# A change to a kernel

A Trainium2 kernel in raw Bass. Each change is traced through the code before it is run; then its result is given, and at the end why.

## The inputs

From the reference program:

~~~python
kernel_name = 'mk_xattn_ffn_d4_seqx_r8_f945d0'
~~~

The reference program's inputs, by name, type and shape:

~~~text
x: float32 [32, 128, 128]
ctx_768: float32 [32, 128, 96]
L0_xattn_Wv: float32 [64, 128]
L0_xattn_bv: float32 [64]
L0_xattn_Wt: float32 [64, 96]
L0_xattn_bt: float32 [64]
L0_ffn_router_w: float32 [8, 128]
L0_ffn_actor_w1: float32 [50, 128]
L0_ffn_actor_b1: float32 [50]
L0_ffn_actor_w2: float32 [6, 50]
L0_ffn_actor_b2: float32 [6]
L0_ffn_gate_w: float32 [8, 336, 128]
L0_ffn_up_w: float32 [8, 336, 128]
L0_ffn_down_w: float32 [8, 128, 336]
L1_xattn_Wq: float32 [128, 128]
L1_xattn_bq: float32 [128]
L1_xattn_Wk: float32 [96, 128]
L1_xattn_bk: float32 [128]
L1_xattn_Wv: float32 [96, 128]
L1_xattn_bv: float32 [128]
L1_ffn_Wr: float32 [128, 8]
L1_ffn_W1: float32 [8, 128, 512]
L1_ffn_W2: float32 [8, 512, 128]
L2_xattn_Wq: float32 [128, 128]
L2_xattn_bq: float32 [128]
L2_xattn_Wk: float32 [96, 128]
L2_xattn_bk: float32 [128]
L2_xattn_Wv: float32 [96, 128]
L2_xattn_bv: float32 [128]
L2_xattn_Wo: float32 [128, 128]
L2_xattn_bo: float32 [128]
L2_ffn_gate_W: float32 [8, 128]
L2_ffn_w1_e: float32 [8, 128, 512]
L2_ffn_w3_e: float32 [8, 128, 512]
L2_ffn_w2_e: float32 [8, 512, 128]
L2_ffn_w1_s: float32 [8, 128, 64]
L2_ffn_w3_s: float32 [8, 128, 64]
L2_ffn_w2_s: float32 [8, 64, 128]
L3_xattn_Wq: float32 [128, 128]
L3_xattn_bq: float32 [128]
L3_xattn_Wk: float32 [128, 96]
L3_xattn_bk: float32 [128]
L3_xattn_Wv: float32 [128, 96]
L3_xattn_bv: float32 [128]
L3_xattn_Wo: float32 [128, 128]
L3_xattn_bo: float32 [128]
L3_ffn_Wr: float32 [128, 8]
L3_ffn_br: float32 [8]
L3_ffn_W1: float32 [8, 128, 256]
L3_ffn_b1: float32 [8, 256]
L3_ffn_W2: float32 [8, 256, 128]
L3_ffn_b2: float32 [8, 128]
~~~

## The kernel

This version passes the check below. Parts that the changes do not touch are left out, as marked.

~~~python
from contextlib import ExitStack
import concourse.bass as bass
from concourse import mybir
ALU = mybir.AluOpType
ACT = mybir.ActivationFunctionType
AX = mybir.AxisListType
F32 = mybir.dt.float32
U32 = mybir.dt.uint32
P = 128
GROUPS = 8
T = 4
N = T * P
# ... lines 13 to 19 left out
LN_EPS, COS_EPS = 1e-5, 1e-8
# ... lines 21 to 34 left out
STEPS = GROUPS // 2
ROUNDS = [(1, 0), (1, 4), (2, 0), (2, 4), (3, 0), (3, 4)]
MAX_TILES = 40
LIST = STEPS * N
# ... lines 39 to 49 left out
ROUTED = [[(L, u, j) for j in range(MAX_TILES)] for u, (L, g0) in enumerate(ROUNDS)]
SHARED = [[(2, None, (g, t)) for g in range(g0, g0 + STEPS) for t in range(T)] for g0 in (0, 4)]
SEGMENTS = [ROUTED[0], ROUTED[1], SHARED[0], ROUTED[2], SHARED[1], ROUTED[3], ROUTED[4], ROUTED[5]]
TILES = [tile for segment in SEGMENTS for tile in segment]
FIRST = [sum(map(len, SEGMENTS[:k])) for k in range(len(SEGMENTS) + 1)]
ROUTED_NO = [sum(u is not None for _, u, _ in TILES[:n]) for n in range(len(TILES) + 1)]
GATED_NO = [sum(L == 2 for L, _, _ in TILES[:n]) for n in range(len(TILES) + 1)]
ROUND_END = [FIRST[k + 1] for k in (0, 1, 3, 5, 6, 7)]
# ... lines 58 to 64 stand in the diff
        self.per = [per] * units if isinstance(per, int) else list(per) + [0] * (units - len(per))
        self.base = [reps * sum(self.per[:L]) for L in range(units)]
    def at(self, layer, g, k):
        return g * self.per[layer] + (self.base[layer] + self.credit + k)
def build(nc, d, out):
    with ExitStack() as ctx:
# ... lines 71 to 74 left out
        def semaphore(name):
# ... lines 76 to 85 left out
        before = const[:, P + 4:P + 68].rearrange("p (e j) -> p e j", j=EXPERTS)
# ... lines 87 to 174 left out
        gate_back = sb("gate_back", [P, 2, T])
# ... lines 176 to 194 left out
        yg = ytmp
# ... lines 196 to 205 left out
        G, U, X = up[0:3]
# ... lines 207 to 223 left out
        proj_read = signal("proj_read", [4, 2, 2, 2])
        kv_read = signal("kv_read", [0, 1, 0, 0])
        kbd_done = signal("kbd_done", [0, 0, 1, 1])
# ... lines 227 to 234 left out
        xnT_done = norm_signals("xnT_done")
        x2T_done = signal("x2T_done", [1, 0, 1, 0])
# ... lines 237 to 251 left out
        aoT_done = signal("aoT_done", [0, 0, T, T])
        wo_done = signal("wo_done", [0, 0, 1, 1])
        bo_done = signal("bo_done", [0, 0, 1, 1])
        resid = signal("resid", 1)
        logits = signal("logits", 1)
        lg_done = signal("lg_done", 1)
# ... lines 258 to 278 left out
        rstep = signal("rstep", [0, 4, 4, 4])
# ... lines 280 to 282 left out
        gathered = [signal(f"gathered{s}", [0, 0, 16 * T, 16 * T, 16 * T]) for s in range(2)]
        cstep = signal("cstep", [0, 0, 1, 1, 1])
        combined = signal("combined", [0, 0, 1, 1, 1], 1)
        zeroed = semaphore("zeroed")
        xsT_psum, xsT_done = semaphore("xsT_psum"), semaphore("xsT_done")
        tile_g, tile_h = semaphore("tile_g"), semaphore("tile_h")
        tile_u, tile_t, tile_w = semaphore("tile_u"), semaphore("tile_t"), semaphore("tile_w")
# ... lines 290 to 295 left out
        def up_bank(L, i, which=0):
# ... lines 297 to 327 left out
        def around(S):
            n, r = divmod(S, PAIRS)
            group = lambda m: CHAIN[m] if 0 <= m < len(CHAIN) else None
            return group(n), group(n - 1), group(n + 1), r
# ... lines 332 to 341 left out
        def round_stored(eng, u):
            for r, stored in enumerate(y_stored):
                eng.wait_ge(stored, 16 * len(range(r, ROUTED_NO[ROUND_END[u]], RING)))
# ... lines 345 to 354 left out
        LN1, LN2 = 0, 1
        block = ctx.enter_context(nc.Block())
        @block.sync
        def _(sp):
# ... lines 359 to 417 left out
            def load_tile(n):
                L, u, j = TILES[n]
# ... lines 420 to 426 left out
            def load_weights(n):
                L, u, j = TILES[n]
# ... lines 429 to 482 left out
        def _(pe):
# ... lines 484 to 487 left out
            def transpose_norm(K, g, w):
                pe.wait_ge(xn_done[w].sem, xn_done[w].at(K, g, 1))
                rows, to = xn2 if K and w == LN2 else xn, D if K < 2 else X
                for t in range(T):
                    mm = pe.transpose(to[:, t * P:(t + 1) * P], rows[:, t, :], ident)
                mm.then_inc(xnT_psum[w].sem, 1)
# ... lines 494 to 507 left out
            def cosine_products(K, g):
                pe.wait_ge(proj_read.sem, proj_read.at(K, g, 4))
# ... lines 510 to 523 left out
            def scores1(g):
                pe.wait_ge(proj_read.sem, proj_read.at(1, g, 2))
# ... lines 526 to 540 left out
            def project_q(K, g):
                pe.wait_ge(xnT_done[LN1].sem, xnT_done[LN1].at(K, g, 1))
                pe.matmul(X[:, :], wq[:, K - 1, :], xnT[:, :], start=True, stop=True).then_inc(proj.sem, 1)
            def project_k(K, g):
                pe.wait_ge(proj_read.sem, proj_read.at(K, g, 1))
                pe.wait_ge(ctx2_loaded[g % 2], 16 * (CHAIN.index((K, g)) // 2 + 1))
                pe.matmul(X[:, :], wk[:, K - 1, :], ctxT2[:, g % 2, :], start=True, stop=True).then_inc(proj.sem, 1)
            def project_v(K, g):
                pe.wait_ge(kbd_done.sem, kbd_done.at(K, g, 1))
# ... lines 550 to 552 left out
            def scores(K, g, r):
                t = r // 2
                if r == 0:
                    pe.wait_ge(proj_read.sem, proj_read.at(K, g, 1))
                    pe.wait_ge(kbd_done.sem, kbd_done.at(K, g, 1))
# ... lines 558 to 564 left out
            def transpose_probs(K, g, r, i):
                q = 2 * r + i
                pe.wait_ge(exp_done.sem, exp_done.at(K, g, q + 1))
                pe.wait_ge(probT_done.sem, probT_done.at(K, g, q))
                for h in range(T):
                    mm = pe.transpose(B4[:, h, :], prob[:, q % 4, h, :], ident)
                mm.then_inc(probT_psum.sem, 1)
            def weigh_values(K, g, r):
                t = r // 2
                if r == 0:
                    pe.wait_ge(proj_read.sem, proj_read.at(K, g, 2))
                pe.wait_ge(probT_done.sem, probT_done.at(K, g, 2 * r + 2))
                if r % 2 == 0:
                    pe.wait_ge(ao_done.sem, ao_done.at(K, g, t))
                for i in range(2):
                    j = 2 * (r % 2) + i
                    cols = slice(32 * j, 32 * j + 32)
                    mm = pe.matmul(D[cols, :], va[:, g % 2, t, cols], probT[:, i, :, :].rearrange("p i q -> p (i q)"),
                                   start=True, stop=True)
                if r % 2:
                    mm.then_inc(av_done.sem, 1)
            def spread_sums(K, g, t):
                pe.wait_ge(rs_wide.sem, rs_wide.at(K, g, t + 1))
                pe.matmul(X[:, 0:P], rwide[:, t % 2, :], ident,
                          start=True, stop=True).then_inc(rs_psum.sem, 1)
            def project_out(K, g):
                pe.wait_ge(aoT_done.sem, aoT_done.at(K, g, T))
                for t in range(T):
                    mm = pe.matmul(X4[:, t, :], aoT[:, t * P:(t + 1) * P], wo[:, K - 2, :], start=True, stop=True)
                mm.then_inc(wo_done.sem, 1)
            def route(K, g):
                pe.wait_ge(xnT_done[LN2].sem, xnT_done[LN2].at(K, g, 1))
                if K == 2:
                    pe.wait_ge(x2T_done.sem, x2T_done.at(K, g, 1))
# ... lines 599 to 603 left out
            def places(K, g):
                pe.wait_ge(mask_done.sem, mask_done.at(K, g, 1))
                pe.sem_inc(alone, 1)
                to = D if K < 2 else X
                pe.matmul(to[:, 0:T * EXPERTS], earlier, mask[:, :, :].rearrange("p t e -> p (t e)"),
                          start=True, stop=True, skip_group_check=True)
                for t in range(T):
                    mm = pe.matmul(to[:, (t + 1) * EXPERTS:(T + 1) * EXPERTS].rearrange("p (u e) -> p u e", e=EXPERTS),
                                   ones[:, :], mask[:, t, :].unsqueeze(1).to_broadcast([P, T - t, EXPERTS]),
                                   start=False, stop=True, skip_group_check=True)
                mm.then_inc(place_psum.sem, 1)
# ... lines 615 to 648 left out
            def up_product(g, i):
                if i == 0:
                    pe.wait_ge(x2T_done.sem, x2T_done.at(0, g, 1))
# ... lines 652 to 676 left out
            def transpose_rows(n):
                r = ROUTED_NO[n]
                if n == 0 or TILES[n - 1][1] != TILES[n][1]:
# ... lines 680 to 685 left out
            def tile_up(n):
                L, u, j = TILES[n]
                w = weights_of(n)
                if u is None:
                    g, t = j
                    if t == 0:
                        pe.wait_ge(x2T_done.sem, x2T_done.at(2, g, 1))
                        pe.wait_ge(shared_loaded, 3 * 16)
                    rows = x2T[:, g % 4, t * P:(t + 1) * P]
                else:
                    r = ROUTED_NO[n]
                    pe.wait_ge(xsT_done, r + 1)
# ... lines 698 to 710 stand in the diff
                    mm.then_inc(tile_u, 1)
            def tile_down(n, turned):
                L, u, j = TILES[n]
                w = weights_of(n)
                pe.wait_ge(tile_h, n + 1)
                if n:
# ... lines 717 to 719 left out
                for c in range(HIDDEN[L] // P):
                    mm = pe.matmul(YT, hT[:, n % 2, c * P:(c + 1) * P],
                                   w[:, DOWN_AT[L] + c * P:DOWN_AT[L] + (c + 1) * P],
                                   start=(c == 0), stop=(c == HIDDEN[L] // P - 1))
                mm.then_inc(tile_y, 1)
            def tile_turns(turns):
                for down, rows, up_ in turns:
                    if down is not None:
                        tile_down(down, ROUTED_NO[down + DEPTH if rows is not None else
                                                  (up_ + 1 if up_ is not None else down + 1)])
                    if rows is not None and TILES[rows][1] is not None:
                        transpose_rows(rows)
                    if up_ is not None:
                        tile_up(up_)
            def step(g):
                if g < STEPS:
# ... lines 736 to 738 left out
                for turns, p in step_slots(g - STEPS):
                    tile_turns(turns)
                    pre(1, g, p)
            def slot(S):
                now, behind, ahead, r = around(S)
                last, _, _, rl = around(S - 1)
                first, second = slot_turns(S)
                if now:
# ... lines 747 to 807 stand in the diff
        @block.scalar
        def _(act):
            act.wait_ge(w_loaded, W0_DMAS)
            for K in (1, 2, 3):
                scale = float(P) ** -0.5 if K == 1 else float(HD) ** -0.5
                ins = act.activation(bqs[:, K - 1:K], bq[:, K - 1:K], ACT.Copy, scale=scale)
            ins.then_inc(started, 1)
            act.wait_ge(started, 2)
            def evacuate_norm(K, g, w):
                act.wait_ge(xnT_psum[w].sem, xnT_psum[w].at(K, g, 1))
                rows, out_ = (D, xnT) if K < 2 else (X, xnT2 if w == LN2 else xnT)
                act.activation(out_[:, :], rows[:, :], ACT.Copy).then_inc(xnT_done[w].sem, 1)
                if w == LN2 and K in (0, 2):
                    act.activation(x2T[:, g % 2 if K == 0 else g % 4, :], rows[:, :], ACT.Copy).then_inc(x2T_done.sem, 1)
            def read_projections(K, g):
                act.wait_ge(proj.sem, proj.at(K, g, 1))
                if K == 0:
                    act.activation(vT, D[0:HID0, :], ACT.Identity, bias=bv0[:, 0:1]).then_inc(proj_read.sem, 1)
                    act.activation(vsq, D[0:HID0, :], ACT.Square, bias=bv0[:, 0:1]).then_inc(proj_read.sem, 1)
                    act.wait_ge(proj.sem, proj.at(K, g, 2))
                    act.activation(tT, A[0:HID0, :], ACT.Copy).then_inc(proj_read.sem, 1)
                    act.activation(tsq, A[0:HID0, :], ACT.Square).then_inc(proj_read.sem, 1)
                    return
                act.activation(qT[:, 0, :], D[:, :], ACT.Identity, bias=bqs[:, K - 1:K], scale=float(P) ** -0.5)\
                    .then_inc(proj_read.sem, 1)
                act.wait_ge(proj.sem, proj.at(K, g, 2))
                act.activation(kT, A[:, :], ACT.Copy).then_inc(proj_read.sem, 1)
            def exponentials1(g):
                act.wait_ge(nmax_done.sem, nmax_done.at(1, g, 1))
                for t in range(T):
                    ins = act.activation(prob[:, 0, t, :], A4[:, t, :], ACT.Exp, bias=nmax[:, 0, t:t + 1],
                                         accum_out=sums[:, 0, t:t + 1])
                ins.then_inc(exp_done.sem, 1)
            def read_queries(K, g):
                act.wait_ge(proj.sem, proj.at(K, g, 1))
                act.activation(qT[:, g % 2, :], X[:, :], ACT.Identity, bias=bqs[:, K - 1:K], scale=float(HD) ** -0.5)\
                    .then_inc(proj_read.sem, 1)
            def spread_keys(K, g):
                act.wait_ge(proj.sem, proj.at(K, g, 2))
                for i in range(4):
                    ins = act.activation(kbd[:, g % 2, i, :], X[:, :], ACT.Copy, scale=head_mask[:, i:i + 1])
                ins.then_inc(kbd_done.sem, 1)
            def read_values(K, g):
                act.wait_ge(proj.sem, proj.at(K, g, 3))
                act.activation(va[:, g % 2, :, :], X4[:, :, :], ACT.Copy).then_inc(proj_read.sem, 1)
            def exponentials(K, g, r, i):
                q = 2 * r + i
                t, j = q // 4, q % 4
                act.wait_ge(nmax_done.sem, nmax_done.at(K, g, q + 1))
                for h in range(T):
                    ins = act.activation(prob[:, q % 4, h, :], scores_in[i][:, h, :], ACT.Exp, bias=nmax[:, i, h:h + 1],
                                         accum_out=sums[:, t % 2, T * j + h:T * j + h + 1])
                ins.then_inc(exp_done.sem, 1)
            def evacuate_probs(K, g, r, i):
                act.wait_ge(probT_psum.sem, probT_psum.at(K, g, 2 * r + i + 1))
                act.activation(probT[:, i, :, :], B4[:, :, :], ACT.Copy).then_inc(probT_done.sem, 1)
            def exp_logits(K, g):
                act.wait_ge(dl_done.sem, dl_done.at(K, g, 1))
                act.activation(ex[:, :, :], dl[:, :, :], ACT.Exp).then_inc(ex_done.sem, 1)
# ... lines 867 to 900 left out
            def tile_hidden(n):
                L = TILES[n][0]
                act.wait_ge(tile_g, n + 1)
                if L == 3:
                    for c in range(HIDDEN[L] // P):
                        ins = act.activation(hT[:, n % 2, c * P:(c + 1) * P], up_of(n)[:, c * P:(c + 1) * P], ACT.Relu,
                                             bias=weights_of(n)[:, B1_AT + c:B1_AT + c + 1])
                    ins.then_inc(tile_h, 1)
                elif L == 2:
                    act.activation(tg[:, n % 2, :], G[:, :], ACT.Tanh, scale=0.5).then_inc(tile_t, 1)
                else:
                    act.activation(hT[:, n % 2, :], up_of(n)[:, :], ACT.Relu).then_inc(tile_h, 1)
            def tile_turns(turns):
                for _, _, up_ in turns:
                    if up_ is not None:
                        tile_hidden(up_)
            def step(g):
                if g < STEPS:
                    for p in range(PRE_LEN[1]):
                        pre(1, g, p)
                    return
                for turns, p in step_slots(g - STEPS):
                    pre(1, g, p)
                    tile_turns(turns)
            def slot(S):
                now, behind, ahead, r = around(S)
                last, _, _, rl = around(S - 1)
                first, second = slot_turns(S)
                if last:
# ... lines 930 to 953 stand in the diff
        @block.vector
        def _(dve):
            dve.memset(ctxT2[C:C + 1, :, :], 1.0).then_inc(started, 1)
            dve.wait_ge(started, 2)
            dve.wait_ge(w_loaded, W0_DMAS)
# ... lines 959 to 961 left out
            def norm_moments(K, g, w):
                if w == LN1 and K == 1:
                    dve.wait_ge(x_added.sem, x_added.at(0, g, EXPERTS))
                if w == LN1 and K > 1:
                    dve.wait_ge(combined.sem, combined.at(K, g, 1))
                if w == LN2:
                    dve.wait_ge(resid.sem, resid.at(K, g, 1))
                dve.wait_ge(mom_done[w].sem, mom_done[w].at(K, g, 0))
                dve.sem_inc(alone, 1)
                for t in range(T):
                    ins = dve.bn_stats(stats[:, w, t, :], x[:, g, t, :])
                ins.then_inc(stats_done[w].sem, 1)
                dve.wait_ge(stats_done[w].sem, stats_done[w].at(K, g, 1))
                dve.sem_inc(alone, 1)
                for t in range(T):
                    ins = dve.bn_aggr(moments[:, w, t, :], stats[:, w, t, :])
                ins.then_inc(mom_done[w].sem, 1)
            def normalize(K, g, w):
                dve.wait_ge(rstd_done[w].sem, rstd_done[w].at(K, g, 1))
                rows = xn2 if K and w == LN2 else xn
                if K and w == LN2 and (K, g) != (1, 0):
                    dve.wait_ge(scattered.sem, scattered.at(K, g, 0))
                for t in range(T):
                    ins = dve.tensor_scalar(rows[:, t, :], x[:, g, t, :], moments[:, w, t, 0:1], rstd[:, w, t:t + 1],
                                            ALU.subtract, ALU.mult)
                ins.then_inc(xn_done[w].sem, 1)
            def cosine(K, g, p):
# ... lines 989 to 991 left out
                if p == 6:
                    dve.wait_ge(cos_psum.sem, cos_psum.at(K, g, 3))
                    for t in range(T):
                        ins = dve.tensor_scalar(rden[:, t, :], D4[:, t, :], norm[:, t:t + 1], 1.0 / COS_EPS,
                                                ALU.mult, ALU.min)
                    ins.then_inc(cos_dve.sem, 1)
                    dve.wait_ge(cos_dve.sem, cos_dve.at(K, g, 1))
                    dve.tensor_tensor(tmp[:, :, :], A4[:, :, :], rden, ALU.mult).then_inc(cos_dve.sem, 1)
                    dve.wait_ge(cos_dve.sem, cos_dve.at(K, g, 2))
                    dve.tensor_tensor(x[:, g, :, :], x[:, g, :, :], tmp[:, :, :], ALU.add).then_inc(resid.sem, 1)
# ... lines 1002 to 1014 left out
            def invert_sums(K, g, t):
                dve.wait_ge(exp_done.sem, exp_done.at(K, g, 4 * t + 4))
                dve.reciprocal(rsum[:, t % 2, :], sums[:, t % 2, :]).then_inc(rsum_done.sem, 1)
                dve.wait_ge(rsum_done.sem, rsum_done.at(K, g, t + 1))
                dve.tensor_copy(rwide[:, t % 2, :].rearrange("p (h d) -> p h d", d=HD),
                                rsum[:, t % 2, :].unsqueeze(2).to_broadcast([P, HEADS, HD])).then_inc(rs_wide.sem, 1)
            def pick_heads(K, g, t):
                dve.wait_ge(av_done.sem, av_done.at(K, g, t + 1))
                dve.tensor_tensor(ao[:, :, :], D4[:, :, :], head_mask.unsqueeze(2).to_broadcast([P, 4, P]),
                                  ALU.mult).then_inc(ao_done.sem, 1)
# ... lines 1025 to 1030 stand in the diff
            def add_attention(K, g):
                dve.wait_ge(wo_done.sem, wo_done.at(K, g, 1))
                dve.wait_ge(bo_done.sem, bo_done.at(K, g, 1))
                dve.tensor_tensor(x[:, g, :, :], x[:, g, :, :], X4[:, :, :], ALU.add).then_inc(resid.sem, 1)
            def add_attention1(K, g):
                dve.wait_ge(av_done.sem, av_done.at(K, g, 1))
                dve.reciprocal(rsum[:, 0, 0:T], sums[:, 0, 0:T]).then_inc(rsum_done.sem, 1)
                dve.wait_ge(rsum_done.sem, rsum_done.at(K, g, 1))
                dve.tensor_tensor(tmp[:, :, :], D4[:, :, :], rsum[:, 0, 0:T].unsqueeze(2).to_broadcast([P, T, P]),
                                  ALU.mult).then_inc(ao_done.sem, 1)
                dve.wait_ge(ao_done.sem, ao_done.at(K, g, 1))
                dve.tensor_tensor(x[:, g, :, :], x[:, g, :, :], tmp[:, :, :], ALU.add).then_inc(resid.sem, 1)
            def gate_start(K, g):
                dve.wait_ge(logits.sem, logits.at(K, g, 1))
                lgp = (B if K < 2 else X)[:, 0:T * EXPERTS].rearrange("p (t e) -> p t e", t=T)
                if K == 3:
                    dve.tensor_tensor(lg[:, :, :], lgp, br3[:, :].unsqueeze(1).to_broadcast([P, T, EXPERTS]),
                                      ALU.add).then_inc(lg_done.sem, 1)
                else:
                    dve.tensor_copy(lg[:, :, :], lgp).then_inc(lg_done.sem, 1)
                dve.wait_ge(lg_done.sem, lg_done.at(K, g, 1))
# ... lines 1052 to 1060 left out
            def find_k(K, g):
# ... lines 1062 to 1064 left out
                dve.scalar_tensor_tensor(out=al[:, :, :], in0=alp, scalar=0.5,
                                         in1=ab2[:, :].unsqueeze(1).to_broadcast(wide),
                                         op0=ALU.mult, op1=ALU.add).then_inc(gstep.sem, 1)
# ... lines 1068 to 1075 left out
                dve.scalar_tensor_tensor(out=al[:, :, :], in0=aeq[:, :, :], scalar=-64.0,
                                         in1=iota1.unsqueeze(1).to_broadcast(wide),
                                         op0=ALU.mult, op1=ALU.add).then_inc(gstep.sem, 1)
# ... lines 1079 to 1081 left out
                dve.scalar_tensor_tensor(out=wsel[:, :, :], in0=rank[:, :, :], scalar=-64.0,
                                         in1=kk[:, :].unsqueeze(2).to_broadcast([P, T, EXPERTS]),
                                         op0=ALU.add, op1=ALU.is_lt).then_inc(gstep.sem, 1)
            def gate_finish(K, g):
# ... lines 1086 to 1088 left out
                if K == 0:
                    dve.wait_ge(ex_done.sem, ex_done.at(K, g, 1))
                    dve.tensor_tensor(wsel[:, :, :], wsel[:, :, :], ex[:, :, :], ALU.mult).then_inc(gstep.sem, 1)
                else:
                    dve.wait_ge(ex_done.sem, ex_done.at(K, g, 1))
                    dve.scalar_tensor_tensor(out=wsel[:, :, :], in0=rank[:, :, :], scalar=2.0, in1=ex[:, :, :],
                                             op0=ALU.is_lt, op1=ALU.mult).then_inc(gstep.sem, 1)
# ... lines 1096 to 1101 left out
                dve.scalar_tensor_tensor(out=gstat[:, :, :] if K else gates[:, g % 2, :, :],
                                         in0=wsel[:, :, :], scalar=GATE_SCALE[K],
                                         in1=grec[:, :].unsqueeze(2).to_broadcast(wide),
                                         op0=ALU.mult, op1=ALU.mult).then_inc(gates_done.sem, 1)
            def rank_sum(K, g):
                dve.wait_ge(rank_pool.sem, rank_pool.at(K, g, 2))
                dve.tensor_reduce(rank[:, :, :].rearrange("p t e -> p (t e)"),
                                  gt[:, :, :, :].rearrange("p t e j -> p (t e) j"), AX.X, ALU.add)\
# ... lines 1110 to 1113 left out
            def find_rows(K, g):
                dve.wait_ge(place_psum.sem, place_psum.at(K, g, 1))
                wide, rows = [P, T, EXPERTS], D if K < 2 else X
                dve.tensor_tensor(place[:, :, :], rows[:, 0:T * EXPERTS].rearrange("p (t e) -> p t e", t=T),
                                  next_row[:, :].unsqueeze(1).to_broadcast(wide), ALU.add).then_inc(rstep.sem, 1)
                dve.wait_ge(rstep.sem, rstep.at(K, g, 1))
                dve.tensor_tensor(next_row[:, :], next_row[:, :], rows[:, T * EXPERTS:(T + 1) * EXPERTS], ALU.add)\
                    .then_inc(rstep.sem, 1)
                dve.wait_ge(gates_done.sem, gates_done.at(K, g, 1))
                for s in range(2):
                    dve.scalar_tensor_tensor(out=pick[:, s, :, :], in0=rank[:, :, :], scalar=float(s),
                                             in1=place[:, :, :], op0=ALU.is_equal, op1=ALU.mult)
                    ins = dve.scalar_tensor_tensor(out=pick[:, 2 + s, :, :], in0=rank[:, :, :], scalar=float(s),
                                                   in1=gstat[:, :, :], op0=ALU.is_equal, op1=ALU.mult)
                ins.then_inc(rstep.sem, 1)
                dve.wait_ge(rstep.sem, rstep.at(K, g, 3))
                dve.tensor_reduce(picked[:, :, :].rearrange("p s t -> p (s t)"),
                                  pick[:, :, :, :].rearrange("p s t e -> p (s t) e"), AX.X, ALU.add)\
                    .then_inc(rstep.sem, 1)
                dve.wait_ge(rstep.sem, rstep.at(K, g, 4))
                dve.tensor_copy(routes[:, g, :, :], picked[:, :, :])
                dve.tensor_copy(pos_now[:, :, :], picked[:, 0:2, :]).then_inc(pos_done.sem, 1)
            def recall(K, g):
# ... lines 1137 to 1152 stand in the diff
                    norm_moments(K, g, LN1)
                if p == 1:
                    normalize(K, g, LN1)
                if K == 0:
                    cosine(K, g, p)
                else:
# ... lines 1159 to 1165 left out
                if p == n:
                    norm_moments(K, g, LN2)
                if p == n + 1:
                    normalize(K, g, LN2)
                if p == n + 3:
                    gate_start(K, g)
                if p == n + 4:
                    rank_sum(K, g)
                    if K == 0:
                        dve.wait_ge(act_pool.sem, act_pool.at(K, g, 1))
                        dve.tensor_scalar(ay2, ay2, GELU_C, 1.0, ALU.mult, ALU.add).then_inc(act_dve.sem, 1)
                if K == 0 and p == n + 5:
                    dve.wait_ge(act1.sem, act1.at(K, g, 2))
                    dve.scalar_tensor_tensor(out=aa, in0=ath, scalar=1.0, in1=ay, op0=ALU.add, op1=ALU.mult)\
# ... lines 1180 to 1214 left out
            def make_table(u):
# ... lines 1216 to 1219 left out
                dve.wait_ge(pos_done.sem, pos_done.at(ROUNDS[u][0], ROUNDS[u][1] + STEPS - 1, 1))
# ... lines 1221 to 1225 left out
                dve.tensor_reduce(ntile[:, :], tcmp, AX.X, ALU.add).then_inc(tstep.sem, 1)
                after(3)
                dve.tensor_tensor(ncmp, ntile[:, :].unsqueeze(1).to_broadcast([P, EXPERTS, EXPERTS]),
                                  before, ALU.mult).then_inc(tstep.sem, 1)
                after(4)
                dve.tensor_reduce(tprev[:, :], ncmp, AX.X, ALU.add).then_inc(tstep.sem, 1)
                after(5)
                dve.tensor_tensor(tend[:, :], tprev[:, :], ntile[:, :], ALU.add).then_inc(tstep.sem, 1)
# ... lines 1234 to 1237 left out
                dve.tensor_tensor(jcmp2, jcmp, ntile[:, :].unsqueeze(1).to_broadcast(per_tile),
                                  ALU.mult).then_inc(tstep.sem, 1)
                after(8)
                dve.tensor_reduce(tile_e[:, :], jcmp, AX.X, ALU.add)
                dve.tensor_reduce(tile_o[:, :], jcmp2, AX.X, ALU.add).then_inc(tstep.sem, 1)
# ... lines 1243 to 1245 left out
                dve.scalar_tensor_tensor(out=tile_r[:, :], in0=tile_e[:, :], scalar=float(LIST // P),
                                         in1=tile_k[:, :], op0=ALU.mult, op1=ALU.add).then_inc(tstep.sem, 1)
# ... lines 1248 to 1252 left out
            def tile_result(n):
                L, u, j = TILES[n]
# ... lines 1255 to 1269 left out
            def tile_gated(n):
                k = GATED_NO[n] + 1
                dve.wait_ge(tile_t, k)
                dve.scalar_tensor_tensor(out=tg[:, n % 2, :], in0=tg[:, n % 2, :], scalar=1.0, in1=G[:, :],
                                         op0=ALU.add, op1=ALU.mult).then_inc(tile_w, 1)
                dve.wait_ge(tile_w, k)
                dve.wait_ge(tile_u, k)
                dve.tensor_tensor(hT[:, n % 2, :], tg[:, n % 2, :], U[:, :], ALU.mult).then_inc(tile_h, 1)
            def tile_turns(turns):
                for down, rows, up_ in turns:
                    if rows is not None and TILES[rows][1] is not None:
                        r = ROUTED_NO[rows]
                        dve.wait_ge(xsT_psum, r + 1)
                        dve.tensor_copy(xsT[:, r % 2, :], XT).then_inc(xsT_done, 1)
                    if down is not None:
                        tile_result(down)
                    if up_ is not None and TILES[up_][0] == 2:
                        tile_gated(up_)
            def step(g):
                if g == STEPS:
                    make_table(0)
                if g < STEPS:
                    for p in range(PRE_LEN[1]):
                        pre(1, g, p)
                    return
                for turns, p in step_slots(g - STEPS):
                    tile_turns(turns)
                    pre(1, g, p)
            def slot(S):
                now, behind, ahead, r = around(S)
# ... lines 1300 to 1338 stand in the diff
                        make_table(ROUNDS.index((K, g - STEPS + 1)))
            def end():
                turns = turns_of(7)
# ... lines 1342 to 1348 stand in the diff
            pool.memset(ones[:, :], 1.0)
            pool.memset(half[:, 0:8], -0.5)
            pool.memset(half[:, 8:16], 0.5)
            pool.memset(eps[:, :], LN_EPS).then_inc(consts, 1)
            pool.memset(gt[:, :, :, :], 0.0).then_inc(consts, 1)
            pool.memset(zeros, 0.0).then_inc(consts, 1)
# ... lines 1355 to 1358 left out
            def inverse_deviation(K, g, w):
                pool.wait_ge(mom_done[w].sem, mom_done[w].at(K, g, 1))
                pool.tensor_tensor(vare[:, w, :], moments[:, w, :, 1], eps[:, :], ALU.add).then_inc(vare_done[w].sem, 1)
                pool.wait_ge(vare_done[w].sem, vare_done[w].at(K, g, 1))
                pool.tensor_tensor(rstd[:, w, :], vare[:, w, :], half[:, 0:T], ALU.pow).then_inc(rstd_done[w].sem, 1)
            def norms(K, g):
# ... lines 1365 to 1367 left out
                pool.tensor_tensor(diag, ident.unsqueeze(1).to_broadcast([P, T, P]),
                                   norm[:, T:2 * T].unsqueeze(2).to_broadcast([P, T, P]), ALU.mult)\
                    .then_inc(norm_pool.sem, 1)
            def count_before(K, g):
                full = [P, T, EXPERTS, EXPERTS]
                pool.wait_ge(compared.sem, compared.at(K, g, 1))
                pool.tensor_tensor(eq[:, :, :, :], eq[:, :, :, :], before.unsqueeze(1).to_broadcast(full),
                                   ALU.mult).then_inc(rank_pool.sem, 1)
# ... lines 1376 to 1387 left out
            def gather(K, g):
                pool.wait_ge(recalled.sem, recalled.at(K, g, 1))
                pool.sem_inc(alone, 1)
                for s in range(2):
                    for t in range(T):
                        pool.indirect_dma_start(
                            out=yg[:, s, t, :], in_=list_from(K, g)[:, :], out_offset=None,
                            in_offset=bass.IndirectOffsetOnAxis(ap=pos_back[:, s, t:t + 1], axis=0))\
                            .then_inc(gathered[s].sem, 16)
            def pre(K, g, p):
# ... lines 1398 to 1406 left out
                if K == 0 and p == n + 4:
                    pool.wait_ge(act1.sem, act1.at(K, g, 1))
                    pool.tensor_tensor(ay2, ay, ay, ALU.mult).then_inc(act_pool.sem, 1)
                    pool.wait_ge(act_dve.sem, act_dve.at(K, g, 1))
                    pool.tensor_tensor(ay2, ay2, ay, ALU.mult).then_inc(act_pool.sem, 1)
            def add_bias(K, g):
                pool.wait_ge(xn_done[LN1].sem, xn_done[LN1].at(K, g, 1))
# ... lines 1414 to 1417 left out
            def hidden(g, i):
# ... lines 1419 to 1422 left out
                pool.tensor_tensor(hid[0:rows, i % HRING, :], tg[0:rows, i % 2, :], uc[0:rows, i % 2, :],
                                   ALU.mult).then_inc(hid_ready.sem, 1)
            def add_expert(g, e):
# ... lines 1426 to 1428 left out
                pool.tensor_tensor(x[:, g, :, :], x[:, g, :, :], ytmp[:, e % 2, :, :], ALU.add)\
# ... lines 1430 to 1444 left out
                        add_expert(g, done_before(0, i))
                add_expert(g, EXPERTS - 1)
            def step(g):
                for p in range(PRE_LEN[1]):
                    pre(1, g, p)
                    if p == NORM2[1] + 7:
# ... lines 1451 to 1467 stand in the diff
            def end():
                for g in range(GROUPS):
                    if g % STEPS == 0:
                        round_stored(pool, 4 + g // STEPS)
                    gather(4, g)
# ... lines 1473 to 1480 left out
    before = np.broadcast_to(np.tril(np.ones((EXPERTS, EXPERTS), np.float32), -1).reshape(1, 64), (P, 64))
# ... lines 1482 to 1528 left out
~~~

## The check

Each version is built for the chip and then run in the instruction-level simulator with its race detector on. The run must end, and the outputs must be finite and agree with the reference within bounds. A version can fail by a data race, a semaphore race, a deadlock, NaN or inf, wrong values, a read of memory that it has not written, or a refusal by the build. The simulator fills memory that was never written with NaN and refuses most reads of bytes that still belong to an earlier tile. The race detector takes semaphore waits and drains, with what follows from them, as order. Queue order serves between TensorE's matmuls and transposes, except in the row-tile case below; on another engine it does not order a compute instruction's write after an earlier compute instruction's read, whatever the distance. It also counts as data races, when nothing orders them, two engines on one PSUM bank and 32-partition quadrant, reads included; two matmuls from different row tiles of one tiling mode into one bank and quadrant; and two Pool instructions in which different Q7 cores both read or both write the same 16 partitions, the cores being counted from each operand's start partition. A wait on an engine's compute instruction covers its earlier compute instructions. Most reads of SBUF or PSUM bytes last written under another tensor's name are refused, padding included.

## Change 1, to the kernel above

~~~diff
--- before.py
+++ after.py
@@ -58,7 +58,7 @@
 PAIRS = QUADS // 2
 CHAIN = [(K, g) for K in (2, 3) for g in range(GROUPS)]
 SPAN = {1: (-6, 24), 2: (24, 42), 3: (42, 56), 4: (57, 74), 5: (74, 88), 6: (105, 136)}
-SLOTS = range(-9, PAIRS * len(CHAIN) + PAIRS)
+SLOTS = range(-10, PAIRS * len(CHAIN) + PAIRS)
 class Signal:
     def __init__(self, sem, per, credit=0, units=LAYERS + 1, reps=GROUPS):
         self.sem, self.credit = sem, credit
@@ -698,13 +698,16 @@
                     pe.wait_ge(wt_loaded[r % WRING], 16 * (r // WRING + 1))
                     rows = xsT[:, r % 2, :]
                 both = L == 2 or n and TILES[n - 1][0] == 2
-                if n > (not both):
+                if L == 2 and TILES[n - 1][0] == 2:
+                    pe.wait_ge(tile_w, GATED_NO[n])
+                elif n > (not both):
                     pe.wait_ge(tile_h, n if both else n - 1)
                 bank_g = up_of(n)
                 for c in range(HIDDEN[L] // P):
                     mm = pe.matmul(bank_g[:, c * P:(c + 1) * P], w[:, c * P:(c + 1) * P], rows, start=True, stop=True)
                 mm.then_inc(tile_g, 1)
                 if L == 2:
+                    pe.wait_ge(tile_h, n)
                     for c in range(HIDDEN[L] // P):
                         mm = pe.matmul(U[:, c * P:(c + 1) * P], w[:, HIDDEN[L] + c * P:HIDDEN[L] + (c + 1) * P], rows,
                                        start=True, stop=True)
@@ -747,61 +750,70 @@
                     scores(*now, r)
                 if last:
                     transpose_probs(*last, rl, 0)
+                if r == 1 and behind:
+                    if now:
+                        pe.wait_ge(proj_read.sem, proj_read.at(*now, 2))
+                    spread_sums(*behind, 3)
+                if r == 3 and now:
+                    if behind:
+                        pe.wait_ge(resid.sem, resid.at(*behind, 1))
+                    spread_sums(*now, 0)
+                if r == 4 and behind:
+                    if ahead:
+                        pe.wait_ge(xnT_done[LN1].sem, xnT_done[LN1].at(*ahead, 1))
+                    elif now:
+                        pe.wait_ge(aoT_done.sem, aoT_done.at(*now, 1))
+                    transpose_norm(*behind, LN2)
+                if r == 7 and now:
+                    if behind:
+                        pe.wait_ge(rstep.sem, rstep.at(*behind, 2))
+                    elif ahead:
+                        pe.wait_ge(kbd_done.sem, kbd_done.at(*ahead, 1))
+                    spread_sums(*now, 2)
+                tile_turns(first)
+                if last:
+                    transpose_probs(*last, rl, 1)
+                if r == 4 and ahead:
+                    if behind:
+                        pe.wait_ge(xnT_done[LN2].sem, xnT_done[LN2].at(*behind, 1))
+                        if behind[0] == 2:
+                            pe.wait_ge(x2T_done.sem, x2T_done.at(*behind, 1))
+                    elif now:
+                        pe.wait_ge(aoT_done.sem, aoT_done.at(*now, 1))
+                    project_q(*ahead)
+                if r == 5 and now:
+                    if behind:
+                        pe.wait_ge(lg_done.sem, lg_done.at(*behind, 1))
+                    elif ahead:
+                        pe.wait_ge(proj_read.sem, proj_read.at(*ahead, 1))
+                    spread_sums(*now, 1)
+                if r == 6 and behind:
+                    if ahead:
+                        pe.wait_ge(kbd_done.sem, kbd_done.at(*ahead, 1))
+                    elif now:
+                        pe.wait_ge(aoT_done.sem, aoT_done.at(*now, 2))
+                    places(*behind)
+                tile_turns(second)
+                if last:
+                    weigh_values(*last, rl)
+                if r == 1 and behind:
+                    project_out(*behind)
                 if r == 3 and ahead:
                     if now:
                         pe.wait_ge(aoT_done.sem, aoT_done.at(*now, 1))
                     transpose_norm(*ahead, LN1)
                 if r == 4 and behind:
+                    if ahead:
+                        pe.wait_ge(proj_read.sem, proj_read.at(*ahead, 1))
                     route(*behind)
                 if r == 5 and ahead:
                     if now:
                         pe.wait_ge(aoT_done.sem, aoT_done.at(*now, 2))
                     project_k(*ahead)
-                tile_turns(first)
-                if last:
-                    transpose_probs(*last, rl, 1)
-                if r == 1 and behind:
-                    project_out(*behind)
-                if r == 3 and behind:
-                    if ahead:
-                        pe.wait_ge(xnT_done[LN1].sem, xnT_done[LN1].at(*ahead, 1))
-                    elif now:
-                        pe.wait_ge(aoT_done.sem, aoT_done.at(*now, 1))
-                    transpose_norm(*behind, LN2)
-                if r == 4 and ahead:
-                    if behind:
-                        pe.wait_ge(lg_done.sem, lg_done.at(*behind, 1))
-                    project_q(*ahead)
-                if r == 5 and behind:
-                    if ahead:
-                        pe.wait_ge(kbd_done.sem, kbd_done.at(*ahead, 1))
-                    elif now:
-                        pe.wait_ge(aoT_done.sem, aoT_done.at(*now, 2))
-                    places(*behind)
-                if r == 6 and ahead:
-                    if behind:
-                        pe.wait_ge(rstep.sem, rstep.at(*behind, 2))
+                if r == 7 and ahead:
+                    if now:
+                        pe.wait_ge(aoT_done.sem, aoT_done.at(*now, 3))
                     project_v(*ahead)
-                tile_turns(second)
-                if last:
-                    weigh_values(*last, rl)
-                if last and rl % 2:
-                    t = rl // 2
-                    if r == 2 and behind:
-                        pe.wait_ge(resid.sem, resid.at(*behind, 1))
-                    if r == 4:
-                        if ahead:
-                            pe.wait_ge(proj_read.sem, proj_read.at(*ahead, 1))
-                        elif behind:
-                            pe.wait_ge(lg_done.sem, lg_done.at(*behind, 1))
-                    if r == 6:
-                        if ahead:
-                            pe.wait_ge(proj_read.sem, proj_read.at(*ahead, 2))
-                        elif behind:
-                            pe.wait_ge(rstep.sem, rstep.at(*behind, 2))
-                    if r == 0:
-                        pe.wait_ge(aoT_done.sem, aoT_done.at(*last, 3))
-                    spread_sums(*last, t)
             def end():
                 tile_turns(turns_of(7))
             run(lambda: first_group(pe, pre), trip, step, slot, end, pe)
@@ -930,24 +942,27 @@
                     evacuate_probs(*last, rl, 0)
                 if now:
                     exponentials(*now, r, 0)
+                if not first and last:
+                    evacuate_probs(*last, rl, 1)
+                if r == 4 and behind:
+                    evacuate_norm(*behind, LN2)
+                tile_turns(first[:1])
+                if now:
+                    exponentials(*now, r, 1)
+                tile_turns(first[1:])
+                if first and last:
+                    evacuate_probs(*last, rl, 1)
+                if r == 4 and ahead:
+                    read_queries(*ahead)
+                tile_turns(second)
+                if r == 5 and behind:
+                    exp_logits(*behind)
                 if r == 3 and ahead:
                     evacuate_norm(*ahead, LN1)
                 if r == 5 and ahead:
                     spread_keys(*ahead)
-                if now:
-                    exponentials(*now, r, 1)
-                tile_turns(first)
-                if last:
-                    evacuate_probs(*last, rl, 1)
-                if r == 3 and behind:
-                    evacuate_norm(*behind, LN2)
-                if r == 4 and ahead:
-                    read_queries(*ahead)
-                if r == 4 and behind:
-                    exp_logits(*behind)
-                if r == 6 and ahead:
+                if r == 7 and ahead:
                     read_values(*ahead)
-                tile_turns(second)
             def end():
                 tile_turns(turns_of(7))
             run(lambda: first_group(act, pre), trip, step, slot, end, act)
@@ -1025,6 +1040,7 @@
                 dve.wait_ge(ao_done.sem, ao_done.at(K, g, t + 1))
                 dve.tensor_reduce(ao_sum[:, :], ao[:, :, :].rearrange("p i q -> p q i"), AX.X, ALU.add)\
                     .then_inc(ao_summed.sem, 1)
+            def divide_heads(K, g, t):
                 dve.wait_ge(ao_summed.sem, ao_summed.at(K, g, t + 1))
                 dve.wait_ge(rs_psum.sem, rs_psum.at(K, g, t + 1))
                 dve.tensor_tensor(aoT[:, t * P:(t + 1) * P], ao_sum[:, :], X[:, 0:P], ALU.mult).then_inc(aoT_done.sem, 1)
@@ -1137,16 +1153,15 @@
                 dve.wait_ge(combined.sem, combined.at(K, g, 0))
                 dve.tensor_copy(gate_back[:, :, :], routes[:, g, 2:4, :])
                 dve.tensor_copy(pos_back[:, :, :], routes[:, g, 0:2, :]).then_inc(recalled.sem, 1)
-            def combine(K, g):
-                for s in range(2):
-                    dve.wait_ge(gathered[s].sem, gathered[s].at(K, g, 16 * T))
-                    if s:
-                        dve.wait_ge(cstep.sem, cstep.at(K, g, 1))
-                    for t in range(T):
-                        ins = dve.scalar_tensor_tensor(out=x[:, g, t, :], in0=yg[:, s, t, :],
-                                                       scalar=gate_back[:, s, t:t + 1], in1=x[:, g, t, :],
-                                                       op0=ALU.mult, op1=ALU.add)
-                    ins.then_inc((combined if s else cstep).sem, 1)
+            def combine(K, g, s):
+                dve.wait_ge(gathered[s].sem, gathered[s].at(K, g, 16 * T))
+                if s:
+                    dve.wait_ge(cstep.sem, cstep.at(K, g, 1))
+                for t in range(T):
+                    ins = dve.scalar_tensor_tensor(out=x[:, g, t, :], in0=yg[:, s, t, :],
+                                                   scalar=gate_back[:, s, t:t + 1], in1=x[:, g, t, :],
+                                                   op0=ALU.mult, op1=ALU.add)
+                ins.then_inc((combined if s else cstep).sem, 1)
             def pre(K, g, p):
                 n = NORM2[K]
                 if p == 0:
@@ -1300,39 +1315,43 @@
                 last, _, _, rl = around(S - 1)
                 before_last, _, _, rb = around(S - 2)
                 first, second = slot_turns(S)
-                if before_last and rb % 2:
-                    pick_heads(*before_last, rb // 2)
-                if last and rl % 2:
-                    invert_sums(*last, rl // 2)
-                if r == 3 and behind:
-                    normalize(*behind, LN2)
-                if r == 6 and behind:
-                    find_rows(*behind)
                 if now:
                     score_max(*now, r, 0)
                     score_max(*now, r, 1)
+                if last and rl % 2:
+                    invert_sums(*last, rl // 2)
+                if r == 5 and behind:
+                    gate_start(*behind)
+                if before_last and rb % 2:
+                    pick_heads(*before_last, rb // 2)
+                tile_turns(first)
+                if before_last and rb % 2:
+                    divide_heads(*before_last, rb // 2)
+                if r == 1 and ahead:
+                    combine(*ahead, 0)
+                if r == 2 and ahead:
+                    norm_moments(*ahead, LN1)
+                if r == 3 and ahead:
+                    normalize(*ahead, LN1)
+                tile_turns(second)
+                if r == 6 and behind:
+                    find_rows(*behind)
+                if r == 1 and ahead:
+                    combine(*ahead, 1)
+                if r == 2 and behind:
+                    add_attention(*behind)
+                    norm_moments(*behind, LN2)
+                if r == 3 and behind:
+                    normalize(*behind, LN2)
                 if r == 5 and behind:
                     rank_sum(*behind)
-                tile_turns(first)
-                if r == 1 and behind:
-                    add_attention(*behind)
-                if r == 2 and behind:
-                    norm_moments(*behind, LN2)
-                if r == 2 and ahead:
-                    combine(*ahead)
-                    norm_moments(*ahead, LN1)
-                if r == 4 and behind:
-                    gate_start(*behind)
-                if r == 5 and behind:
                     gate_finish(*behind)
-                tile_turns(second)
-                if r == 2 and ahead:
-                    normalize(*ahead, LN1)
-                if r == 7:
+                if r == 6:
                     later = around(S + 2 * PAIRS)[0]
                     if later:
                         recall(*later)
-                    if S == SLOTS[0]:
+                if r == 7:
+                    if S == SLOTS[1]:
                         make_table(1)
                     elif around(S - PAIRS)[0] and around(S - PAIRS)[0][1] % STEPS == STEPS - 1:
                         K, g = around(S - PAIRS)[0]
@@ -1342,7 +1361,8 @@
                 for g in range(GROUPS):
                     tile_turns(turns[11 * g:11 * (g + 1)])
                     recall(4, g)
-                    combine(4, g)
+                    combine(4, g, 0)
+                    combine(4, g, 1)
             run(lambda: first_group(dve, pre), trip, step, slot, end, dve)
         @block.gpsimd
         def _(pool):
@@ -1451,17 +1471,18 @@
                         scatter(1, g)
             def slot(S):
                 now, behind, ahead, r = around(S)
-                if r == 0 and ahead:
-                    if ahead[1] % STEPS == 0:
-                        round_stored(pool, 2 * (ahead[0] - 2) + ahead[1] // STEPS)
-                    gather(*ahead)
+                coming = around(S + PAIRS)[2]
+                if r == 7 and coming:
+                    if coming[1] % STEPS == 0:
+                        round_stored(pool, 2 * (coming[0] - 2) + coming[1] // STEPS)
+                    gather(*coming)
+                if r == 2 and ahead:
+                    inverse_deviation(*ahead, LN1)
                 if r == 2 and behind:
                     inverse_deviation(*behind, LN2)
-                if r == 2 and ahead:
-                    inverse_deviation(*ahead, LN1)
-                if r == 4 and behind:
+                if r == 5 and behind:
                     count_before(*behind)
-                if r == 4 and ahead:
+                if r == 5 and ahead:
                     add_bias(*ahead)
                 if r == 6 and behind:
                     scatter(*behind)
~~~

### Trace

1. The hunks, in order.
   - `SLOTS` starts at -10 instead of -9.
   - PE `tile_up`: a gated tile after a gated tile waits `tile_w` before bank G, then `tile_h` before bank U.
   - PE `slot`: every use of bank X is reordered (`spread_sums`, `transpose_norm`, `project_q/k/v/out`, `route`, `places`), with new waits.
   - ACT `slot`: evacuations, exponentials and tile turns are reordered; `exp_logits` moves to r=5 and `read_values` to r=7.
   - DVE: `divide_heads` is split from `pick_heads`; `combine` is split by s; `slot` is reordered; `recall` moves to r=6; `make_table(1)` is at `SLOTS[1]`.
   - DVE `end`: two combine calls.
   - Pool `slot`: `gather` moves to r=7 of the block before, and `count_before` and `add_bias` to r=5.

2. `SLOTS`. At S=-10, divmod by 8 gives n=-2, r=6; now, behind and ahead are None. `later = around(6)[0]` is CHAIN[0], so `recall(2,0)` runs. At S=-9, r=7, `SLOTS[1]` is -9 and `make_table(1)` runs; on Pool `coming = around(-1)[2]` is CHAIN[0]. Middle: S=22 recalls CHAIN[4] and S=23 gathers it. Last: S=119 gives group(16), None. Each recall precedes its gather, and `gather` waits on `recalled`.

3. Does the early `recall` read `routes` before it is ordered? `recall(2,0)` follows `make_table(0)`, which waits `pos_done` of (1,3). `recall(2,4)`, S=22, follows `make_table(1)`, which waits for (1,7). `recall(3,0)` at S=54 follows the table at S=39, and `recall(3,4)` at S=86 the one at S=71. `pos_done` follows the routes copy on DVE. Overwriting `gate_back` and `pos_back` is held by `combined.at(K, g, 0)`. Closed.

4. Can the earlier gather wait for tiles that come later? Pool has nothing between r=6 and r=2 except the gather, so the gather's place in its program order is unchanged. Round 1 has span (-6, 24) and its gather is at 23; the first DVE need is `combine(*ahead, 0)` at slot 25, after `tile_turns(first)`. Round 3 ends at 88 and no span starts before 105, so the passing code must drain that segment's downs in its own span. Whether segment 1 drains likewise is in left-out lines; nothing printed contradicts it.

5. `tile_up`. The first shared tile after a routed one still waits `tile_h` n. For the next, `tile_w` must reach `GATED_NO[n]`, the count of earlier gated tiles. `tile_w` is raised after DVE read G, and that DVE instruction waited `tile_t`, so ACT's read of G is finished too. U is then held by `tile_h` n, raised by the multiply that reads U. Could tanh overwrite `tg[:, n % 2]` while tile n-2 is still read? `tile_w` of n-1 is later on DVE than the multiply of n-2, so that read is covered. Closed.

6. Bank X over one block with all three groups present:
   - r=1: `spread_sums(behind, 3)` waits `proj_read.at(*now, 2)`, the reader of `project_v`. `project_out` waits `aoT_done` T, the reader of the spread.
   - r=3: `spread_sums(now, 0)` waits `resid`, the reader of X4. `transpose_norm(ahead)` waits `aoT_done` 1.
   - r=4: `transpose_norm(behind)` waits `xnT_done[LN1]`. `project_q` waits `xnT_done[LN2]`, and `x2T_done` for K=2, both ACT reads. `route` waits `proj_read` 1.
   - r=5: `spread_sums(now, 1)` waits `lg_done`. `project_k` waits `aoT_done` 2.
   - r=6: `places` waits `kbd_done`.
   - r=7: `spread_sums(now, 2)` waits `rstep` 2, after both reads of the places. `project_v` waits `aoT_done` 3.
   
   Every writer waits for the previous reader, so PE never meets DVE or ACT in this bank.

7. X at the edges. First group (now=CHAIN[0], behind None): `spread_sums(now, 0)` has no explicit wait, but the previous X value is `project_v`, and `weigh_values` at rl=0, slot 1, waited `proj_read` 2. With no now at the end: `spread_sums(behind, 3)` waits `rs_wide` 4, later on DVE than `divide_heads` t=2. `transpose_norm(behind)` waits `xn_done`, later on DVE than `add_attention`. `places` with neither neighbour waits `mask_done`, which lies downstream of the logits read, though its producer line is left out. Closed.

8. Deadlock in a slot. At r=4, ACT does evacuate 0, exponentials 0, perhaps evacuate 1, then `evacuate_norm(behind)`. PE issues scores, probabilities 0, `transpose_norm(behind)`, first, probabilities 1, `project_q`. With `first` empty, ACT's evacuate 1 needs PE's probabilities 1, which need only evacuate 0; no cycle. With `first` non-empty, ACT does evacuate 1 after the tiles, as PE does. At r=5, PE waits `lg_done`; DVE runs `gate_start` after score maxima and `invert_sums`, before any tile turn, and its logits came from slot 4. `exp_logits` needs only `gate_start`, and `gate_finish` comes after `second` on DVE. At r=6, `places` needs `mask_done` from slot 5. No cycle.

9. The `divide_heads` split. `ao_sum` now lives across tile turns. Could the next reduce overwrite it unordered? The next `pick_heads` waits `ao_done` on its own newer instruction before the reduce, which covers the earlier divide. Its index matches PE: r=3, 5, 7, 1 give t=0, 1, 2, 3. `pick_heads` stays before `tile_turns(first)`, so `weigh_values` gets `ao_done` in time. `aoT` is rewritten at r=3 only after `rs_psum`, issued on PE after `project_out`.

10. Does putting `score_max` before `invert_sums` expose `sums` or `nmax`? `invert_sums(t)` runs in slot 2t+2, and exponentials reusing `sums[:, t % 2]` start in 2t+4, behind that slot's `nmax_done`. For `nmax`, even-`rl` slots already had no `invert_sums` in front; the waits inside `score_max` and `scores` are left out, so this rests on them.

11. Normalisation. `combine` s=1 waits `cstep`; `norm_moments(ahead, LN1)` at r=2 waits `combined`. Pool runs ahead then behind at r=2, as DVE does. `add_bias` waits `xn_done`, satisfied in slot 3, and `add_attention` waits `bo_done`.

12. `x2T[:, g % 4]`. The evacuation is one slot later: (2,3) at slot 36, (2,4) at 44, past SHARED[0]'s end at 42. At about one tile per slot, tile 12 of SHARED[0] comes no earlier than 36; there PE transposes before `first`, and ACT evacuates before its tiles. `SHARED[1]` reaches tile 12 likewise no earlier than 68. `va[:, g % 2]` at r=7 is rewritten after `weigh_values` of two groups earlier, ordered through `probT_psum`.

13. Weighing: no fault follows from the printed lines. The riskiest new access is the early G write on `tile_w`, closed by DVE's `tile_w` increment after reading G; next is the X sequence, closed in step 6. What remains is the hidden turn placement and hidden waits around `score_max`. The forecast is a pass.

Verdict before the run: it passes the check (chance of passing: 77 in 100).

### Result

The version passed the check. It also gave the right result on a Trainium2 chip.

## Why change 1 passed

A near version deadlocked:

~~~text
DeadlockException: Deadlock detected!
simulate(): machine quiescent with 24 timeline(s) still parked — deadlock:
  core 0 I-14869: parked on SemWait { wait: SyncWait { sync_type: semaphore, id: 142, ant_name: Some("rs_wide"), wait_mode: sem_ge_imm, wait_value: Some(4), wait_reg: None }, receive_overhead_ns: 29 }
  core 0 I-23375: parked on SemWait { wait: SyncWait { sync_type: semaphore, id: 187, ant_name: Some("tile_g"), wait_mode: sem_ge_imm, wait_value: Some(51), wait_reg: None }, receive_overhead_ns: 8 }
[cut]
~~~

From that version to this one (the hunks that bear on the fault; 6 others are left out):

~~~diff
--- before.py
+++ after.py
@@ -751,6 +751,8 @@
                 if last:
                     transpose_probs(*last, rl, 0)
-                if r == 1 and last:
-                    spread_sums(*last, 3)
+                if r == 1 and behind:
+                    if now:
+                        pe.wait_ge(proj_read.sem, proj_read.at(*now, 2))
+                    spread_sums(*behind, 3)
                 if r == 3 and now:
                     if behind:
~~~

The easiest place to break is the sum spread for the last quarter, t=3, on PE. `invert_sums` for t=3 runs on DVE when `rl` is 7, in slot 0 of the next block, after `dve.wait_ge(exp_done.sem, exp_done.at(K, g, 4 * t + 4))`. So at r=1 the group must be `behind`. This version has `spread_sums(*behind, 3)`, and `proj_read.at(*now, 2)` first frees bank X.

The near version had `if r == 1 and last:` with `spread_sums(*last, 3)`. At r=1, `around(S - 1)` lies in the same block, so `last` equals `now`. In slot 1 PE asks for `rs_wide.at(2, 0, 4)`, likely 4, since the definition of `rs_wide` is left out. That fits the printed wait for 4. The value needs exponentials of later slots, whose scores PE must still issue behind this wait.

The `tile_g` wait for 51 is ACT's `tile_g, n + 1` with n=50. PE's next tile turn stands after `spread_sums`, so it is a consequence. The rule comes from the code and the message: a wait whose increment needs later work on the same in-order queue never ends. The rest of the message is cut, and the other moved hunks are not needed for this stop.

The trace in hindsight. The forecast was right. Steps 6 and 7 decided it for bank X. Step 9 paired r=3, 5, 7, 1 with t=0, 1, 2, 3, and step 10 put `invert_sums(t)` in slot 2t+2; together they put each spread one slot after its sums. Step 8 did not test this wait for deadlock.

Step 8 is false at "`gate_start` after score maxima and `invert_sums`": at r=5 `rl` is 4, so `if last and rl % 2` skips `invert_sums`. The conclusion stands.

Step 5 is false for `SHARED[1]` at "The first shared tile after a routed one still waits `tile_h` n": in `SEGMENTS` the tile before `SHARED[1]` belongs to `ROUTED[2]`, whose L is 2, so its first tile takes the `tile_w` branch. Of the gated tiles, only the first tile of `SHARED[0]` waits `tile_h` before bank G. The step's argument for the next gated tile covers this case, so its conclusion stands.

Step 4's draining and step 12's "no earlier than 36" were guesses about hidden tile placement. Step 10 leaned on left-out waits in `score_max`, steps 7 and 8 on the left-out producer of `mask_done`. The passing run settles these doubts for the checker; the chip run showed the right result.

To carry over. When a per-group instruction moves to another slot of a software pipeline, recompute which group `now`, `behind` or `last` names there, and check that its wait is met by work issued in earlier slots, or ahead of it in the same slot, on every engine involved.
